# A change to a kernel

A Trainium2 kernel in raw Bass. Each change is traced through the code before it is run; then its result is given, and at the end why.

## The inputs

From the reference program:

~~~python
kernel_name = 'mk_adaln_ffn_d2_seqx_r4_25aa64'
~~~

The reference program's inputs, by name, type and shape:

~~~text
x: float32 [32, 64, 1024]
itok_B_0_15: int32 [32]
L0_cond_weight: float32 [16, 1024, 1024]
L0_ffn_W_base: float32 [1024, 1024]
L0_ffn_b_base: float32 [1024]
L0_ffn_W_router: float32 [8, 1024]
L0_ffn_lora_A: float32 [8, 16, 1024]
L0_ffn_lora_B: float32 [8, 1024, 16]
L1_cond_weights: float32 [16, 64, 64]
L1_ffn_up: float32 [16, 64, 256]
L1_ffn_down: float32 [16, 256, 64]
L1_ffn_perm: int32 [1024]
~~~

## The kernel

This version passes the check below. Parts that the changes do not touch are left out, as marked.

~~~python
from contextlib import ExitStack
import concourse.bass as bass
from concourse import mybir
F32 = mybir.dt.float32
F32R = mybir.dt.float32r
I32 = mybir.dt.int32
ALU = mybir.AluOpType
ACT = mybir.ActivationFunctionType
AX_X = mybir.AxisListType.X
P = 128
SEQS, TOK, D = 32, 64, 1024
IDS = 16
EXPERTS, RANK = 8, 16
HEADS, HD, HIDDEN = 16, 64, 256
ER = EXPERTS * RANK
AR = ER + EXPERTS
KT = D // P
SQ = 32
PAIRS = SEQS // 2
GSEQ = 8
GP = GSEQ // 2
GROUPS = SEQS // GSEQ
GT = GSEQ * TOK
STEPS = KT
LAST = GROUPS * STEPS
XBUF = 4
HALF = D // 2
BIG = -3.0e38
SEQ_BITS = 5
CS = KT // 2
GATHERS = range(PAIRS // 4, PAIRS // 4 + KT)
def build(nc, xT, x_seq, ids, adapters, w_base, b_base, lora_a_router, lora_b, mix, up, down, perm, out):
    ctx = ExitStack()
    with ctx:
        def sem(name):
            return ctx.enter_context(nc.semaphore(name))
        start = (nc.sbuf_base + P - 1) // P * P
        used = [0]
        def region(kib):
            used[0] += int(kib * 1024)
            return start + used[0] - int(kib * 1024)
        def at(offset, name, shape, dt=F32):
            return nc.alloc_sbuf_tensor_at(name, shape, dt, offset=offset)
        weights_at = region(64)
        ring = at(weights_at, "ring", [P, KT, 2, D])
# ... lines 46 to 83 left out
        b_lo = at(b_at, "b_lo", [P, KT, P], F32R)
        xres = at(region(8), "xres", [P, XBUF, GT])
        x1_tok = at(region(2), "x1_tok", [P, GT])
        mix_at = region(4)
        mix_sb = at(mix_at, "mix_sb", [P, 2, GP, P])
        h_l = at(mix_at + 2048, "h_l", [P, AR])
        hw = at(mix_at + 2048 + 544, "hw", [P, ER])
# ... lines 91 to 98 left out
        ahead = at(region(0.03125), "ahead", [P, EXPERTS])
        score, first, second, rest, mixw = small[:5]
        m1, m2, gap, th, best1, best2, w1, w2 = (
            (small[5] if i < 4 else small[6])[:, 2 * (i % 4):2 * (i % 4) + 1] for i in range(8))
        assert used[0] <= nc.sbuf_usable_end - start
        wide = [ctx.enter_context(nc.psum_tensor(f"wide{i}", [P, 2, GT], F32)) for i in range(2)]
        banks = [wide[i // 2][:, i % 2, :] for i in range(4)] + \
            [ctx.enter_context(nc.psum_tensor(f"bank{i}", [P, GT], F32)) for i in range(4, 8)]
        acc = [banks[0:2], banks[2:4]]
        turn_ps, router_ps, hw_ps = banks[4:6], banks[6], banks[7]
        base_ps = [banks[4:6], banks[2:4]]
        b_ps = banks[0:2]
        sorted_ps = banks[7]
        u_ps, c_ps, tr_ps, y_ps, d_ps = banks[0:4], banks[4], banks[5], banks[6], banks[7]
        ids_in, sort_ids_in, perm_in, ar_in, b_in, bias_in, mix_in, up_in = (
            sem(n) for n in ("ids_in", "sort_ids_in", "perm_in", "ar_in", "b_in", "bias_in", "mix_in", "up_in"))
        base_in = [sem(f"base_in{j}") for j in range(KT)]
        x_in_in = [sem(f"x_in_in{i}") for i in range(2)]
        slot_in = [[sem(f"slot_in{z}_{k}") for k in range(KT)] for z in range(2)]
        xres_in = [sem(f"xres_in{i}") for i in range(XBUF)]
        stored = [sem(f"stored{i}") for i in range(XBUF)]
        down_in = [sem(f"down_in{i}") for i in range(2)]
        waited = sem("waited")
# ... lines 122 to 125 left out
        rows_ok, row_in_step, row_out_step = (sem(n) for n in ("rows_ok", "row_in_step", "row_out_step"))
        b_tr, b_hi_ok, b_ok, base_tr, base_turned, base_hi_ok, base_ok = (
            sem(n) for n in ("b_tr", "b_hi_ok", "b_ok", "base_tr", "base_turned", "base_hi_ok", "base_ok"))
        block_done, c_tok_ok, turn_done, c_pair_ok, c_kept, last_kept = (
            sem(n) for n in ("block_done", "c_tok_ok", "turn_done", "c_pair_ok", "c_kept", "last_kept"))
        router_done, gap_ok, tanh_ok, chain, hw_ok, hw_tr_done, hw_t_ok = (
            sem(n) for n in ("router_done", "gap_ok", "tanh_ok", "chain", "hw_ok", "hw_tr_done", "hw_t_ok"))
        part_used, c_hi_ok, c_lo_ok, hw_hi_ok, hw_lo_ok, up_hi_ok, up_ok = (
            sem(n) for n in ("part_used", "c_hi_ok", "c_lo_ok", "hw_hi_ok", "hw_lo_ok", "up_hi_ok", "up_ok"))
        c_done, x1_ok, tr_done, x1_tok_ok, y_done, y_hi_ok, y_ok = (
            sem(n) for n in ("c_done", "x1_ok", "tr_done", "x1_tok_ok", "y_done", "y_hi_ok", "y_ok"))
        u_done, act_ok, d_done, fin_ok = (sem(n) for n in ("u_done", "act_ok", "d_done", "fin_ok"))
        x_rows = xT.rearrange("d (g t) -> (d g) t", t=GT)
        out_rows = out.rearrange("d (g t) -> (d g) t", t=GT)
        bias_rows = b_base.rearrange("(d a) -> d a", a=1)
        def over_steps(eng, step):
            step(0, 0)
            step(0, 1)
            with eng.Fori(0, GROUPS - 1) as g:
                for j in range(2, STEPS + 2):
                    step(g + j // STEPS, j % STEPS)
            for j in range(2, STEPS):
                step(GROUPS - 1, j)
        def last_seqs(eng):
            return [eng.value_load(order[0:1, 2, (z + 1) * PAIRS - 1:(z + 1) * PAIRS], min_val=0, max_val=SEQS - 1)
                    for z in range(2)]
        def c_bank(g, j):
            return u_ps[3] if early(g, j, 2) and j == 1 else c_ps
        def early(g, j, n):
            return isinstance(g, int) and g * STEPS + j < n
        block = ctx.enter_context(nc.Block())
        @block.sync
        def _(sp):
            sp.dma_start(perm_sb[:, :], perm).then_inc(perm_in, 16)
            sp.dma_start(my_id[:, :], ids.rearrange("(s a) -> s a", a=1)).then_inc(sort_ids_in, 16)
            sp.dma_start(ids_sb[:, :], ids.rearrange("(a s) -> a s", a=1)).then_inc(ids_in, 16)
            sp.wait_ge(order_ok, 1)
            def of_order(row, t, z, most):
                return sp.value_load(order[0:1, row, bass.ds(t + z * PAIRS, 1)], min_val=0, max_val=most)
            def load_pair(t, half):
                for z in range(2):
# ... lines 167 to 170 left out
                which = [of_order(1, t, z, IDS - 1) for z in range(2)]
                changed = None if isinstance(t, int) and t == 0 else [of_order(3, t, z, 1) for z in range(2)]
                def rows(z, k):
                    sp.dma_start(ring[:, k, z, :], adapters[bass.ds(which[z], 1), k * P:(k + 1) * P, :]
                                 .rearrange("a p o -> p (a o)")).then_inc(slot_in[z][k], 16)
                def rows_of(lists):
                    for k in range(KT):
                        if changed is not None:
                            sp.wait_ge(block_done, (t - 1) * KT + k + 1)
                        for z in lists:
                            rows(z, k)
                if changed is None:
                    rows_of((0, 1))
                    return
                with sp.If(changed[0]):
                    with sp.If(changed[1]):
                        rows_of((0, 1))
                    with sp.Else():
                        rows_of((0,))
                with sp.Else():
                    with sp.If(changed[1]):
                        rows_of((1,))
            load_pair(0, 0)
# ... lines 194 to 198 left out
            def load_up(j):
                for head in range(2):
                    sp.dma_start(up_raw[head * HD:(head + 1) * HD, :],
                                 up[:, (2 * j + head) * HIDDEN:(2 * j + head + 1) * HIDDEN]).then_inc(up_in, 16)
            def load_down(j):
                sp.dma_start(down_sb[:, j % 2, :, :, :], down[:, 2 * j:2 * j + 2, :, :]).then_inc(down_in[j % 2], 16)
            def load_mix(g, p):
                which = [sp.value_load(ids_sb[0:1, bass.ds(g * GSEQ + 2 * p + z, 1)], min_val=0, max_val=IDS - 1)
                         for z in range(2)]
                for z in range(2):
                    sp.dma_start(mix_sb[z * TOK:(z + 1) * TOK, bass.ds(g % 2, 1), p, z * TOK:(z + 1) * TOK],
                                 mix[bass.ds(which[z], 1), :, :].rearrange("a c d -> c a d")).then_inc(mix_in, 16)
# ... lines 211 to 219 left out
            def steps(g, more):
                for j in range(STEPS):
                    if more or j + 1 < STEPS:
                        sp.wait_ge(up_ok, g * STEPS + j + 1)
                        load_up((j + 1) % STEPS)
                    if more and 2 <= j < 2 + GP:
                        if j == 2:
                            sp.wait_ge(y_done, g * STEPS + 1)
                        load_mix(g + 1, j - 2)
                    if more or j + 2 < STEPS:
                        sp.wait_ge(d_done, g * STEPS + j + 1)
                        load_down((j + 2) % STEPS)
# ... lines 232 to 235 left out
        def _(pool):
            def on_its_own():
                pool.sem_inc(waited, 1)
            def gather(dst, table, rows, signal):
                pool.indirect_dma_start(dst, None, table, bass.IndirectOffsetOnAxis(ap=rows, axis=0)) \
                    .then_inc(signal, 16)
            def next_row(rows, stepped, j, n):
                pool.tensor_scalar(rows[:, j:j + 1], rows[:, j:j + 1], 1, None, ALU.add).then_inc(stepped, 1)
                pool.wait_ge(stepped, n + 1)
                on_its_own()
            pool.iota(number[:, :], pattern=[[1, SEQS]], base=0, channel_multiplier=0,
                      allow_small_or_imprecise_dtypes=True).then_inc(number_ok, 1)
            pool.iota(my_number[:, :], pattern=[[0, 1]], base=0, channel_multiplier=1,
                      allow_small_or_imprecise_dtypes=True).then_inc(number_ok, 1)
            pool.memset(ones[:, :], 1.0).then_inc(number_ok, 1)
            pool.memset(ident[:, :], 0.0).then_inc(ident_ok, 1)
# ... lines 252 to 254 left out
            pool.iota(ahead[:, :], pattern=[[-1, EXPERTS]], base=EXPERTS, channel_multiplier=0,
                      allow_small_or_imprecise_dtypes=True).then_inc(consts, 1)
            pool.memset(mix_sb[:, 0, :, :], 0.0).then_inc(consts, 1)
            pool.sem_inc(c_kept, 2)
# ... lines 259 to 261 left out
            def keep_pair(t):
                seqs = [pool.value_load(order[0:1, 2, bass.ds(t + z * PAIRS, 1)], min_val=0, max_val=SEQS - 1)
                        for z in range(2)]
                pool.wait_ge(c_pair_ok, t * 2 + 2)
                on_its_own()
                for z in range(2):
                    pool.tensor_copy(c_all[:, :, bass.ds(seqs[z] * TOK, TOK)], c_pair[:, :, z * TOK:(z + 1) * TOK]) \
                        .then_inc(c_kept, 1)
# ... lines 270 to 282 left out
            def store(g, j):
                next_row(row_out, row_out_step, j, g * STEPS + j)
                pool.wait_ge(fin_ok, g * STEPS + j + 1)
                on_its_own()
                pool.indirect_dma_start(out_rows, bass.IndirectOffsetOnAxis(ap=row_out[:, j:j + 1], axis=0),
                                        xres[:, j % XBUF, :], None).then_inc(stored[j % XBUF], 16)
            def refill(g, j):
                b, nj = j % XBUF, (j + XBUF) % STEPS
                next_row(row_in, row_in_step, nj, g * STEPS + j + XBUF)
                pool.wait_ge(stored[b], (g * (STEPS // XBUF) + j // XBUF + 1) * 16)
                on_its_own()
                gather(xres[:, b, :], x_rows, row_in[:, nj:nj + 1], xres_in[b])
# ... lines 295 to 302 left out
            for b in range(XBUF):
                pool.wait_ge(stored[b], GROUPS * (STEPS // XBUF) * 16)
        @block.tensor
        def _(pe):
            def transposes(dst, srcs, signal):
                for i, src in enumerate(srcs):
                    last = pe.transpose(dst[i // 4][:, (i % 4) * P:(i % 4 + 1) * P], src, ident[:, :])
                last.then_inc(signal, 1)
            def landings(t):
                return [pe.value_load(order[0:1, 4, bass.ds(t + z * PAIRS, 1)], min_val=16, max_val=16 * PAIRS)
                        for z in range(2)]
            def adapter_blocks(i, half, ks, landed):
                for k in ks:
                    if k == 0:
                        pe.wait_ge(x_in_in[half], i * 32 + 32)
                    for z in range(2):
                        pe.wait_ge(slot_in[z][k], landed[z])
                    for h in range(2):
                        for z in range(2):
                            last = pe.matmul(acc[half][h][z * TOK:(z + 1) * TOK, :], x_in[:, half, z, k, :],
                                             ring[:, k, z, h * HALF:(h + 1) * HALF],
                                             start=(k == 0), stop=(k == KT - 1), skip_group_check=True)
                    last.then_inc(block_done, 1)
            def turn(t):
                pe.wait_ge(c_tok_ok, 2)
                transposes(turn_ps, [c_tok[:, k * P:(k + 1) * P] for k in range(KT)], turn_done)
            def router(t):
                pe.wait_ge(c_pair_ok, t * 2 + 2)
                for k in range(KT):
                    last = pe.matmul(router_ps[:, 0:AR], c_pair[:, k, :], ar_sb[:, k, :],
                                     start=(k == 0), stop=(k == KT - 1))
                last.then_inc(router_done, 1)
            def turn_hw(t):
                pe.wait_ge(hw_ok, t + 1)
                pe.transpose(hw_ps[:, 0:P], hw[:, :], ident[:, :]).then_inc(hw_tr_done, 1)
            def turn_base(j):
                pe.wait_ge(base_in[j], 16)
                if j >= 2:
                    pe.wait_ge(base_turned, j - 1)
                transposes(base_ps[j % 2], [base_rows[:, j, k, :] for k in range(KT)], base_tr)
            def pair(i, half):
                t = i * 2 + half
                landed = landings(t)
                adapter_blocks(i, half, range(0, 5), landed)
                turn_hw(t - 2)
                router(t - 1)
                adapter_blocks(i, half, range(5, 8), landed)
            pe.wait_ge(placed_ok, 1)
            pe.matmul(sorted_ps[:, 0:SEQS], ones[:, :], placed[:, :], start=True, stop=True).then_inc(sorted_done, 1)
            pe.wait_ge(ident_ok, 2)
            for j in range(KT // 2):
# ... lines 354 to 364 left out
            adapter_blocks(0, 1, range(5, 8), landed)
            with pe.Fori(1, PAIRS // 2 - 1) as i:
                pair(i, 0)
                pair(i, 1)
# ... lines 369 to 378 left out
            router(PAIRS - 1)
            def base(g, j, part):
                if part == 0 and not early(g, j, 2):
                    pe.wait_ge(x1_ok, g * STEPS + j)
                ks = range(part * KT // CS, (part + 1) * KT // CS)
                if j == 0:
                    pe.wait_ge(c_hi_ok, g * CS + part + 1)
                for k in ks:
                    for w in range(2):
                        pe.matmul(c_bank(g, j)[:, :], base_t[:, j, w, k, :],
                                  c_hi[:, k, :], start=(k == 0 and w == 0), stop=False)
                if j == 0:
                    pe.wait_ge(c_lo_ok, g * CS + part + 1)
                for k in ks:
                    last = pe.matmul(c_bank(g, j)[:, :], base_t[:, j, 0, k, :], c_lo[:, k, bass.ds(g * GT, GT)],
                                     start=False, stop=False)
                if j == STEPS - 1:
                    last.then_inc(part_used, 1)
            def lora(g, j):
                if j == 0:
                    pe.wait_ge(hw_lo_ok, g + 1)
                pe.matmul(c_bank(g, j)[:, :], b_hi[:, j, :], hw_hi[:, :], start=False, stop=False)
                pe.matmul(c_bank(g, j)[:, :], b_lo[:, j, :], hw_hi[:, :], start=False, stop=False)
                pe.matmul(c_bank(g, j)[:, :], b_hi[:, j, :], hw_lo[:, bass.ds(g * GT, GT)],
                          start=False, stop=True).then_inc(c_done, 1)
            def to_tokens(j):
                transposes([tr_ps], [xres[:, j % XBUF, p * P:(p + 1) * P] for p in range(GP)], tr_done)
            def mix_tokens(g, j):
                pe.wait_ge(x1_tok_ok, g * STEPS + j + 1)
                if j == 0:
                    pe.wait_ge(mix_in, (g + 1) * (GSEQ * 16))
                for p in range(GP):
                    last = pe.matmul(y_ps[:, p * P:(p + 1) * P], x1_tok[:, p * P:(p + 1) * P],
                                     mix_sb[:, bass.ds(g % 2, 1), p, :].rearrange("c a d -> c (a d)"),
                                     start=True, stop=True)
                last.then_inc(y_done, 1)
            def up_heads(g, j):
                pe.wait_ge(up_ok, g * STEPS + j + 1)
                pe.wait_ge(y_ok, g * STEPS + j + 1)
                for m in range(2):
                    for n, (w, y) in enumerate(((up_hi, y_hi), (up_lo, y_hi), (up_hi, y_lo))):
                        for head in range(2):
                            rows = slice(head * HD, (head + 1) * HD)
                            last = pe.matmul(u_ps[2 * m + head][:, :], w[rows, m * P:(m + 1) * P], y[rows, :],
                                             start=(n == 0), stop=(n == 2))
                    last.then_inc(u_done, 1)
            def down_heads(g, j):
                pe.wait_ge(act_ok, (g * STEPS + j) * 4 + 4)
                pe.wait_ge(down_in[j % 2], (g * (STEPS // 2) + j // 2 + 1) * 16)
                for m in range(2):
                    for head in range(2):
                        last = pe.matmul(d_ps[head * HD:(head + 1) * HD, :], down_sb[:, j % 2, head, m, :],
                                         act_sb[:, 2 * m + head, :], start=(m == 0), stop=(m == 1),
                                         skip_group_check=True)
                last.then_inc(d_done, 1)
            def first_step():
                for part in range(CS):
                    base(0, 0, part)
                base(0, 1, 0)
                base(0, 1, 1)
                turn_hw(PAIRS - 1)
                base(0, 1, 2)
                pe.wait_ge(b_ok, 1)
                lora(0, 0)
            def second_step():
                pe.wait_ge(x1_ok, 1)
                to_tokens(0)
                base(0, 1, 3)
                lora(0, 1)
                mix_tokens(0, 0)
                pe.wait_ge(x1_ok, 2)
                up_heads(0, 0)
                pe.wait_ge(base_ok, KT)
            def step(g, j):
                if early(g, j, 1):
                    first_step()
                    return
                if early(g, j, 2):
                    second_step()
                    return
                g1, j1 = (g, j - 1) if j >= 1 else (g - 1, STEPS - 1)
                g2, j2 = (g, j - 2) if j >= 2 else (g - 1, STEPS + j - 2)
                base(g, j, 0)
                to_tokens(j1)
                base(g, j, 1)
                down_heads(g2, j2)
                mix_tokens(g1, j1)
                base(g, j, 2)
                base(g, j, 3)
                lora(g, j)
                up_heads(g1, j1)
            pe.wait_ge(base_ok, 6)
            over_steps(pe, step)
            pe.wait_ge(x1_ok, LAST)
            to_tokens(STEPS - 1)
            mix_tokens(GROUPS - 1, STEPS - 1)
            down_heads(GROUPS - 1, STEPS - 2)
            up_heads(GROUPS - 1, STEPS - 1)
            pe.wait_ge(fin_ok, LAST - 1)
            down_heads(GROUPS - 1, STEPS - 1)
        @block.scalar
        def _(act):
            act.dma_start(all_ids[:, :], ids.rearrange("(a s) -> a s", a=1).broadcast_to([SEQS, SEQS])) \
                .then_inc(sort_ids_in, 16)
            act.dma_start(ar_sb[:, :, :], lora_a_router.rearrange("(k p) e -> p k e", p=P)).then_inc(ar_in, 16)
            def out_of_acc(t, half):
                act.wait_ge(block_done, (t + 1) * KT)
                nc.scalar.copy(c_tok[:, 0:HALF], acc[half][0][:, :]).then_inc(c_tok_ok, 1)
            def turned(t):
                act.wait_ge(turn_done, 1)
                act.wait_ge(c_kept, t * 2 + 2)
                nc.scalar.copy(c_pair[:, 0:KT // 2, :], turn_ps[0][:, :].rearrange("p (k t) -> p k t", t=P)) \
                    .then_inc(c_pair_ok, 1)
            def keep_last(half, seqs):
                for z in range(2):
                    nc.scalar.copy(c_all[:, half * KT // 2:(half + 1) * KT // 2, bass.ds(seqs[z] * TOK, TOK)],
                                   turn_ps[half][:, :].rearrange("p (k z t) -> p k z t", z=2, t=TOK)[:, :, z, :]) \
                        .then_inc(last_kept, 1)
            def tanh(t):
                act.wait_ge(gap_ok, t + 1)
                nc.scalar.activation(th, gap, ACT.Tanh, scale=0.5).then_inc(tanh_ok, 1)
            def base_leading(j):
                act.wait_ge(block_done, (PAIRS - 1) * KT + j + 1)
                nc.scalar.copy(base_t[:, j, 0, :, :], base_rows[:, j, :, :]).then_inc(base_hi_ok, 1)
            for j in range(KT):
                act.wait_ge(base_tr, j + 1)
                for h in range(2):
                    last = nc.scalar.copy(base_rows[:, j, h * KT // 2:(h + 1) * KT // 2, :],
                                          base_ps[j % 2][h][:, :].rearrange("p (k o) -> p k o", o=P))
                last.then_inc(base_turned, 1)
            with act.Fori(0, PAIRS - 1) as t:
                tanh(t)
            for j in range(0, 6):
                base_leading(j)
            act.wait_ge(b_tr, 1)
            act.wait_ge(base_ok, 5)
            for h in range(2):
                last = nc.scalar.copy(b_hi[:, h * KT // 2:(h + 1) * KT // 2, :],
                                      b_ps[h][:, :].rearrange("p (j o) -> p j o", o=P))
            last.then_inc(b_hi_ok, 1)
            seqs = last_seqs(act)
            out_of_acc(PAIRS - 1, 1)
            turned(PAIRS - 1)
            keep_last(0, seqs)
            def c_leading(g, part):
                ks = slice(part * KT // CS, (part + 1) * KT // CS)
                if not (isinstance(g, int) and g == 0):
                    act.wait_ge(part_used, (g - 1) * CS + part + 1)
                nc.scalar.copy(c_hi[:, ks, :], c_all[:, ks, bass.ds(g * GT, GT)]).then_inc(c_hi_ok, 1)
            def hw_leading(g):
                nc.scalar.copy(hw_hi[:, :], hw_t[:, bass.ds(g * GT, GT)]).then_inc(hw_hi_ok, 1)
            def gelu(g, j, i):
                act.wait_ge(u_done, (g * STEPS + j) * 2 + i // 2 + 1)
                nc.scalar.activation(act_sb[:, i, :], u_ps[i][:, :], ACT.Gelu).then_inc(act_ok, 1)
            def x1_tokens(g, j):
                act.wait_ge(tr_done, g * STEPS + j + 1)
                nc.scalar.copy(x1_tok[:, :], tr_ps[:, :]).then_inc(x1_tok_ok, 1)
            def up_leading(g, j):
                act.wait_ge(up_in, (g * STEPS + j) * 32 + 32)
                nc.scalar.copy(up_hi[:, :], up_raw[:, :]).then_inc(up_hi_ok, 1)
            def y_leading(g, j):
                act.wait_ge(y_done, g * STEPS + j + 1)
                nc.scalar.copy(y_hi[:, :], y_ps[:, :]).then_inc(y_hi_ok, 1)
            def step(g, j):
                g1, j1 = (g, j - 1) if j >= 1 else (g - 1, STEPS - 1)
                g2, j2 = (g, j - 2) if j >= 2 else (g - 1, STEPS + j - 2)
                if early(g, j, 1):
                    act.wait_ge(base_ok, 6)
                    act.wait_ge(c_kept, PAIRS * 2)
                    act.wait_ge(last_kept, 4)
                    for part in range(CS):
                        c_leading(g, part)
                    tanh(PAIRS - 1)
                    act.wait_ge(hw_t_ok, PAIRS * 2)
                    hw_leading(g)
                    base_leading(6)
                    base_leading(7)
                elif j == 0:
                    act.wait_ge(c_done, g * STEPS)
                    hw_leading(g)
                splits = j == STEPS - 1 and not (isinstance(g, int) and g == GROUPS - 1)
                if not early(g, j, 2):
                    for i in range(4):
                        gelu(g2, j2, i)
                if splits:
                    c_leading(g + 1, 0)
                if not early(g, j, 1):
                    x1_tokens(g1, j1)
                if splits:
                    c_leading(g + 1, 1)
                if not early(g, j, 1):
                    up_leading(g1, j1)
                    y_leading(g1, j1)
                if splits:
                    c_leading(g + 1, 2)
                    c_leading(g + 1, 3)
            over_steps(act, step)
            for i in range(3):
                gelu(GROUPS - 1, STEPS - 2, i)
            x1_tokens(GROUPS - 1, STEPS - 1)
            gelu(GROUPS - 1, STEPS - 2, 3)
            up_leading(GROUPS - 1, STEPS - 1)
            y_leading(GROUPS - 1, STEPS - 1)
            for i in range(4):
                gelu(GROUPS - 1, STEPS - 1, i)
        @block.vector
        def _(dve):
            LINKS = 13
            n_sort = [0]
            def sorted_by(ins):
                n_sort[0] += 1
                ins.then_inc(sorting, 1)
                dve.wait_ge(sorting, n_sort[0])
# ... lines 592 to 621 left out
            for rows in (row_in, row_out):
                nc.vector.tensor_scalar(rows[:, :], perm_sb[:, :], GROUPS, -1, ALU.mult, ALU.add).then_inc(rows_ok, 1)
            dve.wait_ge(consts, 2)
            def out_of_acc(t, half):
                dve.wait_ge(block_done, (t + 1) * KT)
                nc.vector.tensor_copy(c_tok[:, HALF:D], acc[half][1][:, :]).then_inc(c_tok_ok, 1)
            def turn_pair(t, half):
                dve.wait_ge(block_done, (t + 1) * KT)
                dve.wait_ge(c_kept, t * 2 + 2)
                for q in range(P // SQ):
                    for r in range(P // SQ):
                        last = nc.vector.transpose(
                            c_pair[r * SQ:(r + 1) * SQ, :, q * SQ:(q + 1) * SQ],
                            wide[half][q * SQ:(q + 1) * SQ, :, :]
                            .rearrange("p h (k r f) -> p (h k) r f", k=KT // 2, f=SQ)[:, :, r, :])
                last.then_inc(c_pair_ok, 2)
            def turned(t):
                dve.wait_ge(turn_done, 1)
                dve.wait_ge(c_kept, t * 2 + 2)
                nc.vector.tensor_copy(c_pair[:, KT // 2:KT, :],
                                      turn_ps[1][:, :].rearrange("p (k t) -> p k t", t=P)) \
                    .then_inc(c_pair_ok, 1)
            def route(t):
                n = [0]
                def link(ins):
                    n[0] += 1
                    ins.then_inc(chain, 1)
                    dve.wait_ge(chain, t * LINKS + n[0])
                logits = h_l[:, ER:AR]
                dve.wait_ge(router_done, t + 1)
                link(nc.vector.tensor_copy(h_l[:, :], router_ps[:, 0:AR]))
                link(nc.vector.reduce_max(m1, logits, AX_X))
                link(nc.vector.scalar_tensor_tensor(out=score[:, :], in0=logits, scalar=m1,
                                                    in1=ahead[:, :], op0=ALU.is_equal, op1=ALU.mult))
                link(nc.vector.reduce_max(best1, score[:, :], AX_X))
                link(nc.vector.tensor_scalar(first[:, :], score[:, :], best1, None, ALU.is_equal))
                link(nc.vector.scalar_tensor_tensor(out=rest[:, :], in0=first[:, :], scalar=BIG,
                                                    in1=logits, op0=ALU.mult, op1=ALU.add))
                link(nc.vector.reduce_max(m2, rest[:, :], AX_X))
                nc.vector.tensor_tensor(gap, m1, m2, ALU.subtract).then_inc(gap_ok, 1)
                link(nc.vector.scalar_tensor_tensor(out=score[:, :], in0=rest[:, :], scalar=m2,
                                                    in1=ahead[:, :], op0=ALU.is_equal, op1=ALU.mult))
                link(nc.vector.reduce_max(best2, score[:, :], AX_X))
                link(nc.vector.tensor_scalar(second[:, :], score[:, :], best2, None, ALU.is_equal))
                dve.wait_ge(tanh_ok, t + 1)
                nc.vector.tensor_scalar(w1, th, 1.0, None, ALU.add)
                link(nc.vector.tensor_scalar(w2, th, -1.0, 1.0, ALU.mult, ALU.add))
                link(nc.vector.tensor_scalar(mixw[:, :], first[:, :], w1, None, ALU.mult))
                link(nc.vector.scalar_tensor_tensor(out=mixw[:, :], in0=second[:, :], scalar=w2,
                                                    in1=mixw[:, :], op0=ALU.mult, op1=ALU.add))
                nc.vector.tensor_tensor(hw[:, :].rearrange("p (e r) -> p e r", r=RANK),
                                        h_l[:, 0:ER].rearrange("p (e r) -> p e r", r=RANK),
                                        mixw[:, :].rearrange("p (e a) -> p e a", a=1).broadcast_to([P, EXPERTS, RANK]),
                                        ALU.mult).then_inc(hw_ok, 1)
                assert n[0] == LINKS
            def hw_turned(t):
                seqs = [dve.value_load(order[0:1, 2, bass.ds(t + z * PAIRS, 1)], min_val=0, max_val=SEQS - 1)
                        for z in range(2)]
                dve.wait_ge(hw_tr_done, t + 1)
                for z in range(2):
                    nc.vector.tensor_copy(hw_t[:, bass.ds(seqs[z] * TOK, TOK)], hw_ps[:, z * TOK:(z + 1) * TOK]) \
                        .then_inc(hw_t_ok, 1)
            def keep_last(half, seqs):
                for z in range(2):
                    nc.vector.tensor_copy(c_all[:, half * KT // 2:(half + 1) * KT // 2, bass.ds(seqs[z] * TOK, TOK)],
                                          turn_ps[half][:, :].rearrange("p (k z t) -> p k z t", z=2, t=TOK)[:, :, z, :]) \
                        .then_inc(last_kept, 1)
            def base_rest(j):
                dve.wait_ge(base_hi_ok, j + 1)
                nc.vector.tensor_tensor(base_t[:, j, 1, :, :], base_rows[:, j, :, :],
                                        base_t[:, j, 0, :, :].bitcast(F32), ALU.subtract).then_inc(base_ok, 1)
            def pair(t, half):
                turn_pair(t, half)
                hw_turned(t - 1)
                route(t)
            turn_pair(0, 0)
            route(0)
            with dve.Fori(0, PAIRS // 2 - 2) as i:
                pair(i * 2 + 1, 1)
                pair(i * 2 + 2, 0)
            pair(PAIRS - 3, 1)
            turn_pair(PAIRS - 2, 0)
            hw_turned(PAIRS - 3)
            route(PAIRS - 2)
            for j in range(0, 6):
                base_rest(j)
            seqs = last_seqs(dve)
            out_of_acc(PAIRS - 1, 1)
            turned(PAIRS - 1)
            keep_last(1, seqs)
            hw_turned(PAIRS - 2)
            dve.wait_ge(b_hi_ok, 1)
            for h in range(2):
                ks = slice(h * KT // 2, (h + 1) * KT // 2)
                last = nc.vector.tensor_tensor(b_lo[:, ks, :], b_ps[h][:, :].rearrange("p (j o) -> p j o", o=P),
                                               b_hi[:, ks, :].bitcast(F32), ALU.subtract)
            last.then_inc(b_ok, 1)
            dve.wait_ge(bias_in, KT * 16)
            def c_rest(g, part):
                ks = slice(part * KT // CS, (part + 1) * KT // CS)
                dve.wait_ge(c_hi_ok, g * CS + part + 1)
                nc.vector.tensor_tensor(c_lo[:, ks, bass.ds(g * GT, GT)], c_all[:, ks, bass.ds(g * GT, GT)],
                                        c_hi[:, ks, :].bitcast(F32), ALU.subtract).then_inc(c_lo_ok, 1)
            def hw_rest(g):
                dve.wait_ge(hw_hi_ok, g + 1)
                nc.vector.tensor_tensor(hw_lo[:, bass.ds(g * GT, GT)], hw_t[:, bass.ds(g * GT, GT)],
                                        hw_hi[:, :].bitcast(F32), ALU.subtract).then_inc(hw_lo_ok, 1)
            def layer0_out(g, j):
                b = j % XBUF
                dve.wait_ge(c_done, g * STEPS + j + 1)
                dve.wait_ge(xres_in[b], (g * (STEPS // XBUF) + j // XBUF + 1) * 16)
                nc.vector.scalar_tensor_tensor(out=xres[:, b, :], in0=c_bank(g, j)[:, :], scalar=bias[:, j:j + 1],
                                               in1=xres[:, b, :], op0=ALU.add, op1=ALU.add).then_inc(x1_ok, 1)
            def up_rest(g, j):
                dve.wait_ge(up_hi_ok, g * STEPS + j + 1)
                nc.vector.tensor_tensor(up_lo[:, :], up_raw[:, :], up_hi[:, :].bitcast(F32),
                                        ALU.subtract).then_inc(up_ok, 1)
            def y_rest(g, j):
                dve.wait_ge(y_hi_ok, g * STEPS + j + 1)
                nc.vector.tensor_tensor(y_lo[:, :], y_ps[:, :], y_hi[:, :].bitcast(F32),
                                        ALU.subtract).then_inc(y_ok, 1)
            def result(g, j):
                b = j % XBUF
                dve.wait_ge(d_done, g * STEPS + j + 1)
                nc.vector.tensor_tensor(xres[:, b, :], d_ps[:, :], xres[:, b, :], ALU.add).then_inc(fin_ok, 1)
            def step(g, j):
                g1, j1 = (g, j - 1) if j >= 1 else (g - 1, STEPS - 1)
                g2, j2 = (g, j - 2) if j >= 2 else (g - 1, STEPS + j - 2)
                if early(g, j, 1):
                    for part in range(CS):
                        c_rest(g, part)
                    route(PAIRS - 1)
                    hw_turned(PAIRS - 1)
                if j == 0:
                    hw_rest(g)
                splits = j == STEPS - 1 and not (isinstance(g, int) and g == GROUPS - 1)
                if splits:
                    c_rest(g + 1, 0)
                    c_rest(g + 1, 1)
                if not early(g, j, 2):
                    result(g2, j2)
                if not early(g, j, 1):
                    up_rest(g1, j1)
                    y_rest(g1, j1)
                if splits:
                    c_rest(g + 1, 2)
                layer0_out(g, j)
                if splits:
                    c_rest(g + 1, 3)
                if early(g, j, 2) and j == 1:
                    base_rest(6)
                    base_rest(7)
            over_steps(dve, step)
            up_rest(GROUPS - 1, STEPS - 1)
            y_rest(GROUPS - 1, STEPS - 1)
            result(GROUPS - 1, STEPS - 2)
            result(GROUPS - 1, STEPS - 1)
def kernel(x, itok_B_0_15, L0_cond_weight, L0_ffn_W_base, L0_ffn_b_base, L0_ffn_W_router, L0_ffn_lora_A,
           L0_ffn_lora_B, L1_cond_weights, L1_ffn_up, L1_ffn_down, L1_ffn_perm):
    import numpy as np
    import concourse.bacc as bacc
    from concourse.bass_utils import run_bass_kernel_spmd
    x, L0_cond_weight, lora_a, lora_b, router, up, down = (
# ... lines 785 to 801 left out
    args = [nc.dram_tensor(f"{k}_dram", a.shape, mybir.dt.from_np(a.dtype), kind="ExternalInput").ap()
            for k, a in arrays.items()]
    out = nc.dram_tensor("out_dram", (D, SEQS * TOK), F32, kind="ExternalOutput").ap()
    build(nc, *args, out)
    result = run_bass_kernel_spmd(nc, [{f"{k}_dram": a for k, a in arrays.items()}], core_ids=[0])
    return result.results[0]["out_dram"].T.reshape(SEQS, TOK, D)
~~~

## The check

Each version is built for the chip and then run in the instruction-level simulator with its race detector on. The run must end, and the outputs must be finite and agree with the reference within bounds. A version can fail by a data race, a semaphore race, a deadlock, NaN or inf, wrong values, a read of memory that it has not written, or a refusal by the build. The simulator fills memory that was never written with NaN and refuses most reads of bytes that still belong to an earlier tile. The race detector takes semaphore waits and drains, with what follows from them, as order. Queue order serves between TensorE's matmuls and transposes, except in the row-tile case below; on another engine it does not order a compute instruction's write after an earlier compute instruction's read, whatever the distance. It also counts as data races, when nothing orders them, two engines on one PSUM bank and 32-partition quadrant, reads included; two matmuls from different row tiles of one tiling mode into one bank and quadrant; and two Pool instructions in which different Q7 cores both read or both write the same 16 partitions, the cores being counted from each operand's start partition. A wait on an engine's compute instruction covers its earlier compute instructions. Most reads of SBUF or PSUM bytes last written under another tensor's name are refused, padding included.

## Change 1, to the kernel above

~~~diff
--- before.py
+++ after.py
@@ -28,6 +28,7 @@
 BIG = -3.0e38
 SEQ_BITS = 5
 CS = KT // 2
+SPLIT_ORDER = (0, 1, 4, 2, 3, 5, 6, 7)
 GATHERS = range(PAIRS // 4, PAIRS // 4 + KT)
 def build(nc, xT, x_seq, ids, adapters, w_base, b_base, lora_a_router, lora_b, mix, up, down, perm, out):
     ctx = ExitStack()
@@ -109,7 +110,8 @@
         base_ps = [banks[4:6], banks[2:4]]
         b_ps = banks[0:2]
         sorted_ps = banks[7]
-        u_ps, c_ps, tr_ps, y_ps, d_ps = banks[0:4], banks[4], banks[5], banks[6], banks[7]
+        u_ps, c_ps, y_ps, d_ps = banks[0:4], banks[4], banks[6], banks[7]
+        second_ps, tr_ps = banks[5], (banks[7], banks[5])
         ids_in, sort_ids_in, perm_in, ar_in, b_in, bias_in, mix_in, up_in = (
             sem(n) for n in ("ids_in", "sort_ids_in", "perm_in", "ar_in", "b_in", "bias_in", "mix_in", "up_in"))
         base_in = [sem(f"base_in{j}") for j in range(KT)]
@@ -150,10 +152,10 @@
             return [eng.value_load(order[0:1, 2, (z + 1) * PAIRS - 1:(z + 1) * PAIRS], min_val=0, max_val=SEQS - 1)
                     for z in range(2)]
         def c_bank(g, j):
-            return u_ps[3] if early(g, j, 2) and j == 1 else c_ps
+            return second_ps if early(g, j, 2) and j == 1 else c_ps
         def early(g, j, n):
             return isinstance(g, int) and g * STEPS + j < n
-        block = ctx.enter_context(nc.Block())
+        block = ctx.enter_context(nc.Block(no_gpsimd_drain=True))
         @block.sync
         def _(sp):
             sp.dma_start(perm_sb[:, :], perm).then_inc(perm_in, 16)
@@ -401,8 +403,8 @@
                 pe.matmul(c_bank(g, j)[:, :], b_lo[:, j, :], hw_hi[:, :], start=False, stop=False)
                 pe.matmul(c_bank(g, j)[:, :], b_hi[:, j, :], hw_lo[:, bass.ds(g * GT, GT)],
                           start=False, stop=True).then_inc(c_done, 1)
-            def to_tokens(j):
-                transposes([tr_ps], [xres[:, j % XBUF, p * P:(p + 1) * P] for p in range(GP)], tr_done)
+            def to_tokens(j, way):
+                transposes([tr_ps[way]], [xres[:, j % XBUF, p * P:(p + 1) * P] for p in range(GP)], tr_done)
             def mix_tokens(g, j):
                 pe.wait_ge(x1_tok_ok, g * STEPS + j + 1)
                 if j == 0:
@@ -423,30 +425,32 @@
                                              start=(n == 0), stop=(n == 2))
                     last.then_inc(u_done, 1)
             def down_heads(g, j):
-                pe.wait_ge(act_ok, (g * STEPS + j) * 4 + 4)
                 pe.wait_ge(down_in[j % 2], (g * (STEPS // 2) + j // 2 + 1) * 16)
+                pe.wait_ge(fin_ok, g * STEPS + j)
                 for m in range(2):
+                    pe.wait_ge(act_ok, (g * STEPS + j) * 4 + 2 * m + 2)
                     for head in range(2):
                         last = pe.matmul(d_ps[head * HD:(head + 1) * HD, :], down_sb[:, j % 2, head, m, :],
                                          act_sb[:, 2 * m + head, :], start=(m == 0), stop=(m == 1),
                                          skip_group_check=True)
                 last.then_inc(d_done, 1)
             def first_step():
+                pe.wait_ge(base_ok, 1)
                 for part in range(CS):
                     base(0, 0, part)
-                base(0, 1, 0)
-                base(0, 1, 1)
+                pe.wait_ge(base_ok, 2)
+                for part in range(2):
+                    base(0, 1, part)
                 turn_hw(PAIRS - 1)
                 base(0, 1, 2)
                 pe.wait_ge(b_ok, 1)
                 lora(0, 0)
             def second_step():
+                base(0, 1, 3)
                 pe.wait_ge(x1_ok, 1)
-                to_tokens(0)
-                base(0, 1, 3)
+                to_tokens(0, 0)
                 lora(0, 1)
                 mix_tokens(0, 0)
-                pe.wait_ge(x1_ok, 2)
                 up_heads(0, 0)
                 pe.wait_ge(base_ok, KT)
             def step(g, j):
@@ -458,23 +462,19 @@
                     return
                 g1, j1 = (g, j - 1) if j >= 1 else (g - 1, STEPS - 1)
                 g2, j2 = (g, j - 2) if j >= 2 else (g - 1, STEPS + j - 2)
-                base(g, j, 0)
-                to_tokens(j1)
-                base(g, j, 1)
+                for part in range(CS - 1):
+                    base(g, j, part)
+                mix_tokens(g1, j1)
+                base(g, j, CS - 1)
+                lora(g, j)
                 down_heads(g2, j2)
-                mix_tokens(g1, j1)
-                base(g, j, 2)
-                base(g, j, 3)
-                lora(g, j)
                 up_heads(g1, j1)
-            pe.wait_ge(base_ok, 6)
             over_steps(pe, step)
             pe.wait_ge(x1_ok, LAST)
-            to_tokens(STEPS - 1)
+            to_tokens(STEPS - 1, 1)
             mix_tokens(GROUPS - 1, STEPS - 1)
             down_heads(GROUPS - 1, STEPS - 2)
             up_heads(GROUPS - 1, STEPS - 1)
-            pe.wait_ge(fin_ok, LAST - 1)
             down_heads(GROUPS - 1, STEPS - 1)
         @block.scalar
         def _(act):
@@ -506,16 +506,19 @@
                     last = nc.scalar.copy(base_rows[:, j, h * KT // 2:(h + 1) * KT // 2, :],
                                           base_ps[j % 2][h][:, :].rearrange("p (k o) -> p k o", o=P))
                 last.then_inc(base_turned, 1)
-            with act.Fori(0, PAIRS - 1) as t:
+            with act.Fori(0, PAIRS - 2) as t:
                 tanh(t)
-            for j in range(0, 6):
+            for j in range(0, 5):
                 base_leading(j)
+            tanh(PAIRS - 2)
             act.wait_ge(b_tr, 1)
-            act.wait_ge(base_ok, 5)
+            act.wait_ge(base_ok, 3)
             for h in range(2):
                 last = nc.scalar.copy(b_hi[:, h * KT // 2:(h + 1) * KT // 2, :],
                                       b_ps[h][:, :].rearrange("p (j o) -> p j o", o=P))
             last.then_inc(b_hi_ok, 1)
+            for j in range(5, 7):
+                base_leading(j)
             seqs = last_seqs(act)
             out_of_acc(PAIRS - 1, 1)
             turned(PAIRS - 1)
@@ -530,9 +533,9 @@
             def gelu(g, j, i):
                 act.wait_ge(u_done, (g * STEPS + j) * 2 + i // 2 + 1)
                 nc.scalar.activation(act_sb[:, i, :], u_ps[i][:, :], ACT.Gelu).then_inc(act_ok, 1)
-            def x1_tokens(g, j):
-                act.wait_ge(tr_done, g * STEPS + j + 1)
-                nc.scalar.copy(x1_tok[:, :], tr_ps[:, :]).then_inc(x1_tok_ok, 1)
+            def x1_tokens(way):
+                act.wait_ge(tr_done, way + 1)
+                nc.scalar.copy(x1_tok[:, :], tr_ps[way][:, :]).then_inc(x1_tok_ok, 1)
             def up_leading(g, j):
                 act.wait_ge(up_in, (g * STEPS + j) * 32 + 32)
                 nc.scalar.copy(up_hi[:, :], up_raw[:, :]).then_inc(up_hi_ok, 1)
@@ -541,43 +544,36 @@
                 nc.scalar.copy(y_hi[:, :], y_ps[:, :]).then_inc(y_hi_ok, 1)
             def step(g, j):
                 g1, j1 = (g, j - 1) if j >= 1 else (g - 1, STEPS - 1)
-                g2, j2 = (g, j - 2) if j >= 2 else (g - 1, STEPS + j - 2)
                 if early(g, j, 1):
-                    act.wait_ge(base_ok, 6)
+                    act.wait_ge(base_ok, 5)
                     act.wait_ge(c_kept, PAIRS * 2)
                     act.wait_ge(last_kept, 4)
                     for part in range(CS):
                         c_leading(g, part)
+                    base_leading(7)
+                    up_leading(g, j)
                     tanh(PAIRS - 1)
+                    act.wait_ge(base_ok, 6)
                     act.wait_ge(hw_t_ok, PAIRS * 2)
                     hw_leading(g)
-                    base_leading(6)
-                    base_leading(7)
-                elif j == 0:
+                    return
+                if j == 0:
                     act.wait_ge(c_done, g * STEPS)
                     hw_leading(g)
                 splits = j == STEPS - 1 and not (isinstance(g, int) and g == GROUPS - 1)
-                if not early(g, j, 2):
-                    for i in range(4):
-                        gelu(g2, j2, i)
+                if early(g, j, 2):
+                    x1_tokens(0)
                 if splits:
-                    c_leading(g + 1, 0)
-                if not early(g, j, 1):
-                    x1_tokens(g1, j1)
+                    for part in range(CS - 1):
+                        c_leading(g + 1, part)
+                y_leading(g1, j1)
                 if splits:
-                    c_leading(g + 1, 1)
-                if not early(g, j, 1):
-                    up_leading(g1, j1)
-                    y_leading(g1, j1)
-                if splits:
-                    c_leading(g + 1, 2)
-                    c_leading(g + 1, 3)
+                    c_leading(g + 1, CS - 1)
+                for i in range(4):
+                    gelu(g1, j1, i)
+                up_leading(g, j)
             over_steps(act, step)
-            for i in range(3):
-                gelu(GROUPS - 1, STEPS - 2, i)
-            x1_tokens(GROUPS - 1, STEPS - 1)
-            gelu(GROUPS - 1, STEPS - 2, 3)
-            up_leading(GROUPS - 1, STEPS - 1)
+            x1_tokens(1)
             y_leading(GROUPS - 1, STEPS - 1)
             for i in range(4):
                 gelu(GROUPS - 1, STEPS - 1, i)
@@ -701,21 +697,24 @@
                 pair(i * 2 + 2, 0)
             pair(PAIRS - 3, 1)
             turn_pair(PAIRS - 2, 0)
+            for j in SPLIT_ORDER[0:3]:
+                base_rest(j)
             hw_turned(PAIRS - 3)
             route(PAIRS - 2)
-            for j in range(0, 6):
+            for j in SPLIT_ORDER[3:5]:
                 base_rest(j)
             seqs = last_seqs(dve)
             out_of_acc(PAIRS - 1, 1)
-            turned(PAIRS - 1)
-            keep_last(1, seqs)
-            hw_turned(PAIRS - 2)
             dve.wait_ge(b_hi_ok, 1)
             for h in range(2):
                 ks = slice(h * KT // 2, (h + 1) * KT // 2)
                 last = nc.vector.tensor_tensor(b_lo[:, ks, :], b_ps[h][:, :].rearrange("p (j o) -> p j o", o=P),
                                                b_hi[:, ks, :].bitcast(F32), ALU.subtract)
             last.then_inc(b_ok, 1)
+            turned(PAIRS - 1)
+            keep_last(1, seqs)
+            hw_turned(PAIRS - 2)
+            base_rest(SPLIT_ORDER[5])
             dve.wait_ge(bias_in, KT * 16)
             def c_rest(g, part):
                 ks = slice(part * KT // CS, (part + 1) * KT // CS)
@@ -744,35 +743,48 @@
                 b = j % XBUF
                 dve.wait_ge(d_done, g * STEPS + j + 1)
                 nc.vector.tensor_tensor(xres[:, b, :], d_ps[:, :], xres[:, b, :], ALU.add).then_inc(fin_ok, 1)
+            def x1_turned(g, j):
+                b = j % XBUF
+                dve.wait_ge(x1_ok, g * STEPS + j + 1)
+                for q in range(P // SQ):
+                    for f in range(P // SQ):
+                        last = nc.vector.transpose(
+                            x1_tok[q * SQ:(q + 1) * SQ, :].rearrange("p (c f) -> p c f", f=P)[:, :, f * SQ:(f + 1) * SQ],
+                            xres[f * SQ:(f + 1) * SQ, b, :].rearrange("p (c q t) -> p c q t", c=GP, t=SQ)[:, :, q, :])
+                last.then_inc(x1_tok_ok, 1)
             def step(g, j):
                 g1, j1 = (g, j - 1) if j >= 1 else (g - 1, STEPS - 1)
-                g2, j2 = (g, j - 2) if j >= 2 else (g - 1, STEPS + j - 2)
+                g3, j3 = (g, j - 3) if j >= 3 else (g - 1, STEPS + j - 3)
                 if early(g, j, 1):
                     for part in range(CS):
                         c_rest(g, part)
                     route(PAIRS - 1)
                     hw_turned(PAIRS - 1)
+                    hw_rest(g)
+                    layer0_out(g, j)
+                    up_rest(g, j)
+                    for i in SPLIT_ORDER[6:8]:
+                        base_rest(i)
+                    return
+                if not early(g, j, 3):
+                    result(g3, j3)
                 if j == 0:
                     hw_rest(g)
                 splits = j == STEPS - 1 and not (isinstance(g, int) and g == GROUPS - 1)
                 if splits:
                     c_rest(g + 1, 0)
                     c_rest(g + 1, 1)
-                if not early(g, j, 2):
-                    result(g2, j2)
-                if not early(g, j, 1):
-                    up_rest(g1, j1)
-                    y_rest(g1, j1)
+                y_rest(g1, j1)
                 if splits:
                     c_rest(g + 1, 2)
                 layer0_out(g, j)
+                up_rest(g, j)
+                if not (isinstance(g, int) and g == GROUPS - 1 and j == STEPS - 1):
+                    x1_turned(g, j)
                 if splits:
                     c_rest(g + 1, 3)
-                if early(g, j, 2) and j == 1:
-                    base_rest(6)
-                    base_rest(7)
             over_steps(dve, step)
-            up_rest(GROUPS - 1, STEPS - 1)
+            result(GROUPS - 1, STEPS - 3)
             y_rest(GROUPS - 1, STEPS - 1)
             result(GROUPS - 1, STEPS - 2)
             result(GROUPS - 1, STEPS - 1)
~~~

### Trace

**1. The hunks in order.**
- SPLIT_ORDER is new: (0,1,4,2,3,5,6,7).
- c_ps stays bank 4. `second_ps` is bank 5; `tr_ps` becomes banks 7 and 5. c_bank(0,1) moves from bank 3 to bank 5. The Block gets `no_gpsimd_drain=True`.
- to_tokens takes a way. down_heads waits on fin_ok and splits its act_ok wait. PE step order changes and the base_ok waits change.
- ACT: tanh(14) moves after base_leading(0..4). The b_hi wait drops to base_ok 3. x1_tokens remains for steps 0 and 31 only. gelu lags one step, and up_leading(s) runs in step s.
- DVE: base_rest is reordered, b_lo comes before turned, x1_turned is new, and result lags three steps. Steps are numbered s = 8g+j below.

**2. Do the base_ok counts name the right j?** Counts 1 to 8 mean j = 0,1,4,2,3,5,6,7. `pe.wait_ge(base_ok, 1)` precedes base(0,0) and count 2 precedes base(0,1), so j=0 and j=1 are ready. `base_ok, KT` precedes step 2. base_rest(4) needs base_hi_ok 5, which needs block_done 125. The printed pair puts blocks 0..4 before turn_hw and router, and those blocks need nothing from DVE's later work. The printed part shows no cycle; the exact tail on PE is left out.

**3. Handover at pair 15.** DVE runs base_rest 0,1,4, then hw_turned(13) and route(14). ACT runs tanh 0..13, base_leading 0..4, then tanh(14), which route(14) awaits: no cycle. ACT then needs b_tr and base_ok 3, both independent of DVE's out_of_acc. DVE waits b_hi_ok after its own out_of_acc, while ACT's out_of_acc follows b_hi. turned then sees c_tok_ok 2. base_rest(5) needs base_hi_ok 6, signalled by ACT after b_hi.

**4. Are lowered waits safe for overlays?** The address lines of base_rows, b_hi, c_hi, hw_hi and up_hi are left out. Old counts 5 and 6 covered j 0..4 and 0..5; new count 3 includes j=4 and new count 5 covers 0..4. up_leading(0,0) and b_lo now precede an ordered finish of base_rest(5). Whether they share its bytes is not printed. This remains a risk, not a finding.

**5. Banks 4, 5 and 7 at the start.** Bank 5 last held turn_ps[1], read by DVE turned and keep_last. ACT waits last_kept 4 before c_hi_ok, and base(0,0) waits c_hi_ok, so bases in banks 4 and 5 follow. Bank 7: turn_hw(15) is read by hw_turned(15), which precedes layer0_out(0); `pe.wait_ge(x1_ok, 1)` orders to_tokens(0,0). ACT reads it before gelu(0), and down_heads(0) waits act_ok 2. Banks 0..3 were released through b_ok and c_tok_ok. The dropped x1_ok 2 protected bank 3, which c_bank no longer uses.

**6. First steps.** ACT step 0: c_leading, base_leading(7), up_leading(0), tanh(15), hw_leading. DVE: c_rest, route(15), hw_turned(15) brings hw_t_ok to 32, hw_rest, layer0_out, up_rest(0), base_rest 6 and 7. PE reaches lora(0) after hw_ok 16 and hw_lo_ok 1. SP's first load_up is left out, so up_in 32 cannot be confirmed at the earlier place.

**7. Is the steady loop cyclic?** Take s=10. PE: base(10) needs x1_ok 10; mix(9) needs x1_tok_ok 10, from x1_turned(9). down_heads(8) needs act_ok 36 (ACT step 9) and fin_ok 8. The latter is result(7), first in DVE step 10, which needs d_done 8 from PE step 9. up_heads(9) needs y_ok 10 and up_ok 10. ACT: y_leading(9), gelu(9), up_leading(10). DVE: y_rest(9), layer0_out(10), up_rest(10), x1_turned(10). SP loads up 10 after d_done 9, which is down_heads(8) in this same PE step; that does not need up 10. No cycle.

**8. Split step s=15.** ACT waits part_used 5,6,7, given by base parts 0..2 before mix(14). Part 3 follows mix on PE and y_leading(14) on ACT. At s=16, base part 3 needs c_rest(2,3), after x1_turned(15), whose up chain ended in PE step 15. Open.

**9. Overwrites.**
- x1_tok: x1_turned(s) follows y_rest(s-1), hence mix(s-1).
- y_ps: mix(s) follows x1_turned(s), hence both readers of s-1. Mix(31) also has x1_ok 32.
- act_sb: gelu(s) waits u_done, and up_heads(s) follows down_heads(s-1) on PE.
- u_ps: up_heads(s) follows down_heads(s-1), whose m=1 wait is act_ok 4s.
- up_hi and y_hi: both are rewritten after gelu's last u_done of the prior use.
- d_ps: closed by `pe.wait_ge(fin_ok, g * STEPS + j)`.
- xres: result(s) waits d_done, which descends from mix(s) and x1_tok_ok(s), so the transposed read is over.

**10. Is x1_turned right?** Both views are [32, 4, 32]. It gives x1_tok[32q+t, 128c+32f+i] = xres[32f+i, 128c+32q+t], the full block transpose. The Trainium skill (VectorE page) says DVE transposes 32×32 blocks only, which this decomposition respects. It has one SBUF input, so the two-quadrant hang does not arise. The same-engine read has `dve.wait_ge(x1_ok, ...)`, as that page's DRAIN warning demands.

**11. Pool ring.** layer0_out(s) needs the refill after store(s-4). result(s-4) ran in DVE step s-1. A refill delayed one store also works, since result(s-3) opens step s. The pool's driving loop is left out; a two-step delay would stall.

**12. Tail and counts.** x1_tok_ok: ACT gives 1, DVE steps 1..30 give 31, ACT gives 32. tr_done reaches 2. down_heads(30) needs fin_ok 30, met by result(29), first in DVE's tail, after d_done 30 from PE step 31. down_heads(31) needs fin_ok 31 from result(30), after y_rest(31), which needs mix(31). up_leading and up_rest each run 32 times. The final transpose in bank 5 follows x1_ok 32. No wait can be met by a wrong increment.

**13. Block flag.** Pool ends by waiting on all stored counts, and DVE consumes every refill. The Trainium skill does not say more of this flag.

**14. Weighing.** No printed fault was found. The riskiest new access is x1_turned's write of x1_tok, closed by the y_hi_ok wait in y_rest before it. Unseen overlays around base_rest(5) and the unseen pool and SP loops hold the remaining doubt. The forecast is a pass.

Verdict before the run: it passes the check (chance of passing: 80 in 100).

### Result

The version failed with a data race.

~~~text
RaceCondition: Single-core race (core 0)
READ(xres_83) without proper synchronization with prior op WRITE(xres_83) that updates xres_in3 to 16, but this READ only waited on xres_in3 >= 0. The prior op is SDMA packets on SWDGE queue 0 (qPoolDynamic) engines 0,1,2,3,4,5,6,7,8,9,10,11,12,13,14,15 (#27 on engine 0).
Prior Instruction I-2253 :  PL DMACopy out=[dt.float32@xres_83_set+1536:[[2048, 128], [1, 512]]] in=[dt.float32@xT_dram_set:[[512, 4096], [1, 512]], dt.int32@row_in_98_set+3:[[8, 128], [1, 1]], R[Pool_last_index_2251]] queue=qPoolDynamic mode=Copy oob_is_err=True cce_op=AluOpType.bypass single_packet=False ant_dge_precooked=False  update:S[xres_in3]+=16
Current Instruction I-5506 : DVE TensorTensor wait:S[d_done]>=R[DVE_tmp_5503] out=[dt.float32@xres_83_set+1536:[[2048, 128], [1, 512]]] in=[dt.float32@bank7_set:[[512, 128], [1, 512]], dt.float32@xres_83_set+1536:[[2048, 128], [1, 512]]] op=AluOpType.add  update:S[fin_ok]++1
~~~

## Trying a fix

The message names a DVE `TensorTensor` add of bank 7 and `xres` slot 3, which increments `fin_ok`: it is `result`. It waited on `d_done` through a register and counts only `xres_in3 >= 0`, so nothing orders it after the Pool gather that raises `xres_in3` to 16 and writes the slot. `over_steps` peels only steps 0 and 1, so step 2 is first traced inside `Fori`. There `g` is no Python int and `early(g, j, 3)` is false. At g=0, j=2 this calls `result(-1, 7)`: the wait is for -8+7+1=0, and 7 % 4 is slot 3. Changing the lag from two to three steps set this off; the extra `fin_ok` increment also falsifies trace step 12. DVE needs step 2 peeled, which skips only that result and keeps the lag. The other engines test at most two steps.

~~~diff
--- before.py
+++ after.py
@@ -141,11 +141,11 @@
         out_rows = out.rearrange("d (g t) -> (d g) t", t=GT)
         bias_rows = b_base.rearrange("(d a) -> d a", a=1)
-        def over_steps(eng, step):
-            step(0, 0)
-            step(0, 1)
+        def over_steps(eng, step, first=2):
+            for j in range(first):
+                step(0, j)
             with eng.Fori(0, GROUPS - 1) as g:
-                for j in range(2, STEPS + 2):
+                for j in range(first, STEPS + first):
                     step(g + j // STEPS, j % STEPS)
-            for j in range(2, STEPS):
+            for j in range(first, STEPS):
                 step(GROUPS - 1, j)
         def last_seqs(eng):
@@ -784,5 +784,5 @@
                 if splits:
                     c_rest(g + 1, 3)
-            over_steps(dve, step)
+            over_steps(dve, step, 3)
             result(GROUPS - 1, STEPS - 3)
             y_rest(GROUPS - 1, STEPS - 1)
~~~

With `first=3`, DVE traces step 2 with g=0 as an int and skips the result. Its loop then covers steps 3 to 26 and its tail 27 to 31, so `fin_ok` rises 29 times in the steps and three times after them: 32. Other engines keep their two peeled steps. The remaining risk is a stall in Pool's left-out loop, now that the false `fin_ok` increment is gone, or a hidden overlay race; both seem unlikely. Chance of passing: 88 in 100.

The patched version passed the check.

The pass confirms that peeling DVE's step 2 removes the stray `result` call; it was not run on a chip. This cures the fault: the three-step lag and every hunk of the change remain, with one more peeled DVE step. `over_steps` could instead peel three steps for PE and ACT too; that was not run. "The other engines test at most two steps" holds for the printed code; for Pool and SP it rests on left-out lines, as does the forecast's stall risk.

## Why change 1 failed

The Trainium skill's DMA page gives the rule: only the full increment of 16 means that a DMA's data has landed. Before change 1 the result's lag was two, which matched the two peeled steps. A chip would be harmed (not run): the stray add can change slot 3 or race its load, and the extra `fin_ok` lets `store` and `down_heads` run one result early.

The trace in hindsight. Step 6 walked only DVE step 0, and step 7 jumped to s=10. No step ran s=2, the first step of the first loop trip, where the new `result(g3, j3)` meets its guard. The helper `isinstance(g, int) and g * STEPS + j < n`, beside two peeled calls in `over_steps`, shows that the guard cannot suppress it there.

Counting results would also have shown it: s=2..31 give 30 calls and the tail gives 3, so `fin_ok` reaches 33 against LAST = 32.

Besides step 12's "No wait can be met by a wrong increment", two closures fall. Step 9's closing of d_ps by `pe.wait_ge(fin_ok, g * STEPS + j)` fails, since that wait can be met one result too soon. Step 9's line for xres considered real results only and missed the call for step -1. Step 5's account of bank 7 likewise leaves out that call's read of the bank, which nothing orders against down_heads(0).

The same off-by-one makes other lines false: step 7's "The latter is result(7)" (`fin_ok` 8 already comes with result(6)), and step 12's matching of `fin_ok` 30 to result(29) and 31 to result(30), which are reached by result(28) and result(29). Step 14's "No printed fault was found" passed over a fault whose deciding lines were printed, so its line that unseen overlays and loops "hold the remaining doubt" is false too.

To carry over. When a change deepens a software pipeline's lag, compare the new lag with the number of peeled steps, and evaluate each `early`-style guard on the first loop trip: where the index is a register, an `isinstance` test is False.
